# A change to a kernel

A Trainium2 kernel in raw Bass for eight cores. Each change is traced through the code before it is run; then its result is given, and at the end why.

## The inputs

From the reference program:

~~~python
kernel_name = 'mk_seq_postln_d2_jaxref_1024_fb6f44'
~~~

The reference program's inputs, by name, type and shape, before any split over the cores:

~~~text
L0_attn_x: float32 [8, 2048, 1024]
L0_attn_W_aiv: float32 [1024, 3072]
L0_attn_decay_bias: float32 [1024]
L0_attn_W_mix: float32 [1024, 1024]
L0_attn_b_mix: float32 [1024]
L0_ffn_packed_weight: int32 [262144]
L0_ffn_weight_scale: float32 [1]
L0_ffn_bias: float32 [1024]
L1_attn_W_qkv: float32 [1024, 3072]
L1_attn_b_qkv: float32 [3072]
L1_attn_W_out: float32 [1024, 1024]
L1_attn_b_out: float32 [1024]
L1_attn_rel_emb_k: float32 [129, 64]
L1_attn_rel_emb_v: float32 [129, 64]
L1_ffn_wqkv: float32 [2, 1024, 1536]
L1_ffn_q_scale: float32 [2, 64]
L1_ffn_k_scale: float32 [2, 64]
L1_ffn_wo: float32 [2, 512, 1024]
L1_ffn_ln_g: float32 [2, 1024]
L1_ffn_ln_b: float32 [2, 1024]
L1_ffn_w1: float32 [2, 1024, 5460]
L1_ffn_b1: float32 [2, 5460]
L1_ffn_w2: float32 [2, 2730, 1024]
L1_ffn_b2: float32 [2, 1024]
~~~

## The kernel

This version passes the check below. Parts that the changes do not touch are left out, as marked.

~~~python
import math
import numpy as np
from contextlib import ExitStack
import concourse.bass as bass
import concourse.mybir as mybir
from concourse.alu_op_type import AluOpType as OP
F32 = mybir.dt.float32
BF16 = mybir.dt.bfloat16
I32 = mybir.dt.int32
AF = mybir.ActivationFunctionType
AX = mybir.AxisListType
D = 1024
# ... lines 13 to 19 left out
NQB = 4
# ... lines 21 to 26 left out
def blk(nb):
    return slice(nb * 512, (nb + 1) * 512)
# ... lines 29 to 46 left out
def stage_scan(c):
# ... lines 48 to 75 left out
    with ExitStack() as es:
# ... lines 77 to 88 left out
        with nc.Block() as block:
# ... lines 90 to 109 left out
            def _(q):
                def load(j):
                    q.dma_start(out=wj[j % 2], in_=bass.AP(dram["W_aiv"].tensor, j * 128 * 3 * D, [[3 * D, 128], [1, 3 * D]])).then_inc(wav_in[j % 2], 16)
                def ternary(s):
                    q.wait_ge(unp, s + 1)
                    q.tensor_scalar(out=c.wq[:].rearrange("p (d o) -> p d o", d=8)[:, :, 256 * s:256 * (s + 1)],
                                    in0=tern[s % 2].rearrange("p (d r) -> p d r", d=8), scalar1=-1.0, scalar2=None, op0=OP.add).then_inc(wq_ok)
                def weighted(j):
                    q.wait_ge(s_done, j + 1)
                    q.wait_ge(inv_out, j + 1)
                    q.tensor_tensor(out=C[j % 2], in0=C[j % 2], in1=A[j % 2], op=OP.mult).then_inc(w_done)
# ... lines 121 to 168 left out
            def _(q):
# ... lines 170 to 174 left out
                for j in range(NDT):
# ... lines 176 to 182 left out
                    q.drain()
# ... lines 184 to 188 left out
                    q.drain()
                    q.activation(out=b, in_=b, func=AF.Sqrt, scale=-1.0, bias=c.cmisc[:, 0:1]).then_inc(a_root)
# ... lines 191 to 193 left out
                    q.activation(out=a, in_=a, func=AF.Exp, scale=-1.0).then_inc(inv_out)
                    q.activation(out=b, in_=b, func=AF.Exp).then_inc(cd_out)
            @block.vector
            def _(q):
# ... lines 198 to 200 left out
                def signal(j):
                    q.wait_ge(i_sig, j + 1)
                    q.wait_ge(v_mm, j + 1)
                    q.tensor_tensor(out=C[j % 2], in0=psum_of(j, "v")[:, 0:T], in1=C[j % 2], op=OP.mult).then_inc(iv_out)
                    q.wait_ge(a_root, j + 1)
                    q.drain()
                    q.scalar_tensor_tensor(out=C[j % 2], in0=B[j % 2], scalar=1e-4, in1=C[j % 2], op0=OP.max, op1=OP.mult).then_inc(s_done)
                def run_decay(j):
                    q.wait_ge(a_ln, j + 1)
                    q.drain()
                    q.tensor_tensor_scan(out=B[j % 2], data0=mask[:], data1=A[j % 2], initial=0.0, op0=OP.mult, op1=OP.add)
                    q.drain()
                    q.tensor_scalar(out=A[j % 2], in0=B[j % 2], scalar1=LN_TINY, scalar2=None, op0=OP.max).then_inc(l_clip)
                def states(j):
# ... lines 215 to 220 left out
                    q.drain()
                    q.tensor_tensor(out=g3, in0=starts(cd, 63), in1=starts(cs, 63), op=OP.mult)
                    q.tensor_tensor_scan(out=G2[:], data0=G1[:], data1=G1[:], initial=1.0, op0=OP.mult, op1=OP.bypass)
                    q.drain()
                    q.tensor_scalar(out=G1[:], in0=G2[:], scalar1=1e-10, scalar2=None, op0=OP.max)
                    q.drain()
                    q.reciprocal(out=G1[:], in_=G1[:])
                    q.drain()
                    q.tensor_tensor(out=G3[:], in0=G3[:], in1=G1[:], op=OP.mult)
                    q.drain()
                    q.tensor_tensor_scan(out=G3[:], data0=G3[:], data1=G3[:], initial=0.0, op0=OP.add, op1=OP.bypass)
                    q.drain()
                    q.tensor_tensor(out=G2[:], in0=G2[:], in1=G3[:], op=OP.mult)
                    q.drain()
                    v = cs[:, 64:T].rearrange("p (c j) -> p c j", j=64)
                    q.tensor_tensor(out=v, in0=v, in1=bass.AP(G2, 0, [[32, 128], [1, 31], [0, 64]]), op=OP.add)
                    q.drain()
                    if j == 2:
                        q.wait_ge(wq_ok, 4)
                    q.tensor_tensor(out=hb[j], in0=cd, in1=cs, op=OP.mult).then_inc(h_done)
# ... lines 241 to 246 left out
                q.drain()
# ... lines 248 to 266 left out
def row_moments(q, st, mv, sc):
    q.drain()
    q.bn_aggr(out=mv[:], in_=st[:])
    q.drain()
    return q.tensor_scalar(out=sc[:, 2:3], in0=mv[:, 0:1], scalar1=-1.0, scalar2=None, op0=OP.mult)
def row_rates(q, c, mv, sc):
    q.activation(out=sc[:, 3:4], in_=mv[:, 1:2], func=AF.Ln, bias=c.cmisc[:, 1:2])
    q.drain()
    q.activation(out=sc[:, 0:1], in_=sc[:, 3:4], func=AF.Exp, scale=-0.5)
    q.drain()
    q.activation(out=sc[:, 1:2], in_=sc[:, 2:3], func=AF.Identity, scale=sc[:, 0:1])
    q.drain()
def stage_mid(c):
# ... lines 280 to 301 left out
    with ExitStack() as es:
        loc = lambda n, s, d=F32: c.local(es, "m_" + n, s, d)
# ... lines 304 to 323 left out
        with nc.Block() as block:
# ... lines 325 to 384 left out
            def _(q):
                def first(t):
# ... lines 387 to 389 left out
                    q.tensor_tensor(out=x, in0=pA[t % 2], in1=x, op=OP.add).then_inc(r1)
                    q.drain()
# ... lines 392 to 396 left out
                def peaks(t):
# ... lines 398 to 401 left out
                    q.tensor_reduce(out=a[:, 0:1].rearrange("p (a o) -> p a o", a=1), in_=xt[t].rearrange("p (a j) -> p a j", a=1),
                                    axis=AX.X, op=OP.max, apply_absolute_value=True)
                    q.drain()
                    q.tensor_scalar(out=a[:, 1:2], in0=a[:, 0:1], scalar1=1e-5, scalar2=None, op0=OP.max)
                    q.drain()
                    q.reciprocal(out=rq[t % 2][:], in_=a[:, 1:2])
                    q.tensor_scalar(out=dq[t % 3][:], in0=a[:, 1:2], scalar1=wsc[:, 0:1], scalar2=1.0 / 127.0, op0=OP.mult, op1=OP.mult)
                    q.drain()
                    q.tensor_scalar(out=rq[t % 2][:], in0=rq[t % 2][:], scalar1=127.0, scalar2=None, op0=OP.mult).then_inc(peak)
                def second(t):
# ... lines 412 to 414 left out
                    q.scalar_tensor_tensor(out=x, in0=pF, scalar=dq[t % 3][:, 0:1], in1=x, op0=OP.mult, op1=OP.add).then_inc(r2)
                    q.drain()
# ... lines 417 to 431 left out
            def _(q):
                def norm1(t):
                    q.wait_ge(s1, t + 1)
                    row_rates(q, c, mv1[t % 2], sc1[t % 2])
                    q.activation(out=xt[t], in_=xt[t], func=AF.Identity, scale=sc1[t % 2][:, 0:1], bias=sc1[t % 2][:, 1:2]).then_inc(y1)
                def scaled(t):
# ... lines 438 to 440 left out
                    q.activation(out=Uq[:], in_=xt[t], func=AF.Identity, scale=rq[t % 2][:, 0:1], bias=mg[:, 0:1]).then_inc(u_done)
# ... lines 442 to 446 left out
                def norm2(t):
                    q.wait_ge(s2, t + 1)
                    row_rates(q, c, mv2[t % 2], sc2[t % 2])
                    q.activation(out=xt[t], in_=xt[t], func=AF.Identity, scale=sc2[t % 2][:, 0:1], bias=sc2[t % 2][:, 1:2]).then_inc(y2)
# ... lines 451 to 465 left out
            def _(q):
# ... lines 467 to 471 left out
                def mix_bias(t):
                    if t >= 4:
                        q.wait_ge(x_in[t], 16)
                    q.tensor_tensor(out=xt[t], in0=xt[t], in1=c.bmB[:], op=OP.add).then_inc(bm_add)
                def bias(t):
                    q.tensor_tensor(out=xt[t], in0=xt[t], in1=fbB[:], op=OP.add).then_inc(b_add)
# ... lines 478 to 498 left out
def stage_rel_setup(c, VE, tabs):
# ... lines 500 to 512 left out
    tab = c.sem("r_tab")
# ... lines 514 to 520 left out
    with ExitStack() as es:
        loc = lambda n, s, d=BF16: c.local(es, n, s, d)
# ... lines 523 to 545 left out
        with nc.Block() as block:
# ... lines 547 to 585 left out
            def _(q):
                def norm_sum(n):
                    side, d, nb = n // 32, (n % 32) // 4, n % 4
# ... lines 589 to 592 left out
                for n in range(64):
                    side, d8, nb = n // 32, (n % 32) // 4, n % 4
# ... lines 595 to 617 left out
                for n in range(32):
                    tt, half = n // 2, n % 2
# ... lines 620 to 626 left out
            def _(q):
                q.wait_ge(tab, 1)
                for n in range(64):
                    side, d8, nb = n // 32, (n % 32) // 4, n % 4
# ... lines 631 to 633 left out
                    if side == 0:
                        q.activation(out=sqb[n % 2][:], in_=pm[:, blk(nb)], func=AF.Square, bias=bq8[:, d8:d8 + 1], scale=0.125).then_inc(sq)
                    else:
                        q.activation(out=sqb[n % 2][:], in_=pm[:, blk(nb)], func=AF.Square, bias=bqc[:, 8 + d8:9 + d8]).then_inc(sq)
                        if nb == 0 and d8 >= 2:
                            q.wait_ge(out_qk[d8 % 2], 16 * (4 + 2 * (d8 // 2)))
                        q.activation(out=st1[d8 % 2][:, blk(nb)], in_=pm[:, blk(nb)], func=AF.Identity, bias=bkl[:, d8:d8 + 1]).then_inc(ev_a)
# ... lines 641 to 648 left out
            def _(q):
# ... lines 650 to 659 left out
                q.drain()
                q.tensor_copy(out=pekE[0:64, 129:256], in_=pekE[0:64, 128:129].to_broadcast((64, 127))).then_inc(tab)
                q.wait_ge(c.x_part, 128)
                for n in range(64):
                    side, d8, nb = n // 32, (n % 32) // 4, n % 4
                    if side == 0:
# ... lines 666 to 668 left out
                        q.tensor_scalar(out=st0[d8 % 2][:, blk(nb)], in0=pm[:, blk(nb)], scalar1=0.125, scalar2=bq8[:, d8:d8 + 1],
                                        op0=OP.mult, op1=OP.add).then_inc(ev_v)
                    else:
# ... lines 672 to 674 left out
                        q.tensor_scalar(out=st2[d8 % 2][:, blk(nb)], in0=pm[:, blk(nb)], scalar1=bkr[:, d8:d8 + 1],
                                        scalar2=None, op0=OP.add).then_inc(ev_v)
# ... lines 677 to 680 left out
                q.tensor_reduce(out=kmx[:, 0:1].rearrange("p (a o) -> p a o", a=1),
                                in_=pb[64:80, 0:T].rearrange("p (a j) -> p a j", a=1), axis=AX.X, op=OP.max).then_inc(n_fin)
                q.wait_ge(t_sq, 1)
                q.tensor_reduce(out=srow[0:1, 130:131].rearrange("p (a o) -> p a o", a=1),
                                in_=srow[0:1, 0:129].rearrange("p (a j) -> p a j", a=1), axis=AX.X, op=OP.max).then_inc(t_sq)
                q.wait_ge(n_rt, 2)
                q.wait_ge(t_mm, 2)
                q.tensor_tensor(out=kmx[:, 1:2], in0=kmx[:, 0:1], in1=pm[0:16, 256:257], op=OP.add).then_inc(n_fin)
                q.drain()
                q.tensor_scalar(out=MQS, in0=qn, scalar1=kmx[:, 1:2], scalar2=-1.0, op0=OP.mult, op1=OP.mult).then_inc(n_fin)
# ... lines 691 to 693 left out
                q.drain()
                for n in range(32):
                    tt, half = n // 2, n % 2
                    q.wait_ge(v_mm, n + 1)
                    q.tensor_tensor(out=bass.AP(VE[tt], 66 * 8 * half, [[1056, 128], [66, 8], [1, 64]]),
                                    in0=pm[:, blk(n % 4)].rearrange("p (h d) -> p h d", h=8),
                                    in1=bvb[:, blk(half)].rearrange("p (h d) -> p h d", h=8), op=OP.add).then_inc(v_ev)
# ... lines 701 to 703 left out
def stage_rel_heads(c, VE, tabs):
    nc, dram = c.nc, c.dram
    XB, xr, hb, pm, pb = c.XB, c.xr, c.hb, c.pm, c.pb
    identb = c.identb
# ... lines 708 to 712 left out
    sc_mm = c.sem("h_sc")
# ... lines 714 to 738 left out
    with ExitStack() as es:
        loc = lambda n, s, d=BF16: c.local(es, n, s, d)
# ... lines 741 to 767 left out
        with nc.Block() as block:
# ... lines 769 to 809 left out
            def _(q):
# ... lines 811 to 814 left out
                def invert(h):
                    q.wait_ge(c_ev, 4 * h + 4)
                    if h >= 1:
                        q.wait_ge(zi_in, 32 * h)
                    q.dma_start(out=bass.AP(dram["sc_z"].tensor, 0, [[T, 2], [1, T]]), in_=ctxU[h % 2][64:66, :]).then_inc(z_out, 16)
                    q.wait_ge(z_out, 16 * (h + 1))
                    q.dma_start(out=zc[:].rearrange("p (r j) -> p r j", r=2),
                                in_=bass.AP(dram["sc_z"].tensor, 0, [[16, 128], [T, 2], [1, 16]])).then_inc(z_in, 16)
                    q.wait_ge(z_rec, h + 1)
                    q.dma_start(out=bass.AP(dram["sc_zi"].tensor, 0, [[16, 128], [T, 2], [1, 16]]),
                                in_=zr[:].rearrange("p (r j) -> p r j", r=2)).then_inc(zi_out, 16)
                    q.wait_ge(zi_out, 16 * (h + 1))
                    if h >= 1:
                        q.wait_ge(o_done, h)
                    q.dma_start(out=zib[0:64, :], in_=bass.AP(dram["sc_zi"].tensor, 0, [[0, 64], [1, T]])).then_inc(zi_in, 16)
                    q.dma_start(out=lzb, in_=bass.AP(dram["sc_zi"].tensor, T, [[0, 64], [1, T]])).then_inc(zi_in, 16)
                load_head(0)
                for h in range(NH):
                    if h + 1 < NH:
                        if h >= 1:
                            q.wait_ge(sc_mm, 36 * h)
                            q.wait_ge(q_mm, 8 * h)
                        load_head(h + 1)
                    else:
                        q.wait_ge(sc_mm, 36 * h)
# ... lines 840 to 846 left out
            def _(q):
# ... lines 848 to 855 left out
                def band_scores(g):
# ... lines 857 to 860 left out
                    for t in range(4):
                        qt = 4 * qb + t
                        lo, hi = (64 if qt == 0 else 0), (192 if qt == NTT - 1 else 256)
# ... lines 864 to 866 left out
                    m.then_inc(sc_mm)
                def unit_scores(g, s):
# ... lines 869 to 884 left out
                    m.then_inc(sc_mm)
# ... lines 886 to 996 left out
            def _(q):
                for g in range(NG):
                    h, qb = g // NQB, g % NQB
                    near, far = orders[qb]
                    if qb == 0:
                        lo, hi = 64, 1024
                    elif qb == NQB - 1:
                        lo, hi = 0, 960
                    else:
                        lo, hi = 0, 1024
# ... lines 1007 to 1010 left out
                    q.activation(out=Pn[qb][:, lo:hi], in_=SB[(9 * g) % 2][:, lo:hi], func=AF.Exp).then_inc(p_exp)
                    for s in range(1, 9):
                        u = (near + far)[s - 1]
                        n = 9 * g + s
                        q.wait_ge(sc_mm, n + 1)
# ... lines 1016 to 1019 left out
            def _(q):
# ... lines 1021 to 1025 left out
                def add_bias(g):
                    qb = g % NQB
                    lo, hi = (64 if qb == 0 else 0), (960 if qb == NQB - 1 else 1024)
                    q.wait_ge(sc_mm, 9 * g + 1)
                    q.wait_ge(b_in[g % 2], 16 * (g // 2 + 1))
                    sb = SB[(9 * g) % 2]
                    q.tensor_tensor(out=sb[:, lo:hi], in0=sb[:, lo:hi], in1=Bn[g % 2][:, lo:hi], op=OP.add).then_inc(x_add)
                def band_out(g):
# ... lines 1034 to 1039 left out
                    q.tensor_tensor(out=a_diag(g, 4 * qb, 4, 0, 0, 128), in0=tiles4(trp),
                                    in1=bass.AP(low, 0, [[128, 128], [0, 4], [1, 128]]), op=OP.mult)
                    q.tensor_tensor(out=tiles4(Aup[g % 2]), in0=tiles4(trp),
                                    in1=bass.AP(up, 0, [[128, 128], [0, 4], [1, 128]]), op=OP.mult)
# ... lines 1044 to 1052 left out
                def values_out(g):
                    h, qb = g // NQB, g % NQB
                    q.wait_ge(av, g + 1)
                    q.tensor_copy(out=ctxU[h % 2][0:66, blk(qb)], in_=ctx[g % 2]).then_inc(c_ev)
                def invert(h):
                    q.wait_ge(z_in, 16 * (h + 1))
                    if h:
                        q.wait_ge(zi_out, 16 * h)
                    q.reciprocal(out=zr[:, 0:16], in_=zc[:, 0:16])
                    q.drain()
                    q.tensor_tensor(out=zr[:, 16:32], in0=zc[:, 16:32], in1=zr[:, 0:16], op=OP.mult).then_inc(z_rec)
                def normalise(h):
                    q.wait_ge(zi_in, 32 * (h + 1))
                    q.tensor_tensor(out=ctxU[h % 2][0:64, :], in0=ctxU[h % 2][0:64, :], in1=zib[0:64, :], op=OP.mult)
                    q.drain()
                    q.scalar_tensor_tensor(out=hb[h // 2][64 * (h % 2):64 * (h % 2) + 64, :], in0=lzb, scalar=pvZ[64:128, 0:1],
                                           in1=ctxU[h % 2][0:64, :], op0=OP.mult, op1=OP.add).then_inc(o_done)
# ... lines 1070 to 1079 left out
                for g in range(NG + 6):
# ... lines 1081 to 1093 left out
                    if g >= 6 and g % NQB == 2 and (g - 6) // NQB < NH:
                        invert((g - 6) // NQB)
# ... lines 1096 to 1106 left out
def stage_rel_out(c):
# ... lines 1108 to 1121 left out
    with ExitStack() as es:
        loc = lambda n, s, d=F32: c.local(es, "ro_" + n, s, d)
# ... lines 1124 to 1132 left out
        with nc.Block() as block:
# ... lines 1134 to 1144 left out
            def _(q):
                def bias(t):
                    if t == 8:
                        q.wait_ge(x_back, 64)
                    q.tensor_tensor(out=xt[t], in0=xt[t], in1=bB[:], op=OP.add).then_inc(b_add)
# ... lines 1150 to 1164 left out
            def _(q):
# ... lines 1166 to 1173 left out
                def x_transposes(t):
# ... lines 1175 to 1178 left out
                    for d in range(NDT):
                        m = q.matmul((xlo, xhi)[d // 4][t % 2][:, 128 * (d % 4):128 * (d % 4 + 1)], xh[t % 2][:, 128 * d:128 * (d + 1)], c.identb[:],
# ... lines 1181 to 1190 left out
            def _(q):
                def summed(t):
# ... lines 1193 to 1195 left out
                    q.tensor_tensor(out=x, in0=pA[t % 2], in1=x, op=OP.add).then_inc(r_done)
                    q.drain()
# ... lines 1198 to 1214 left out
            def _(q):
                def norm(t):
                    q.wait_ge(s_done, t + 1)
                    row_rates(q, c, mv[t % 2], sc[t % 2])
                    q.activation(out=xt[t], in_=xt[t], func=AF.Identity, scale=sc[t % 2][:, 0:1], bias=sc[t % 2][:, 1:2]).then_inc(y_done)
# ... lines 1220 to 1228 left out
def stage_shift(c):
# ... lines 1230 to 1234 left out
    with ExitStack() as es:
# ... lines 1236 to 1238 left out
        with nc.Block() as block:
# ... lines 1240 to 1247 left out
            def _(q):
                for t in range(NTT):
# ... lines 1250 to 1253 left out
                    for d in range(NDT):
                        m = q.matmul((xlo, xhi)[d // 4][t % 4][:, 128 * (d % 4):128 * (d % 4 + 1)], xh[t % 3][:, 128 * d:128 * (d + 1)], c.identb[:],
# ... lines 1256 to 1273 left out
        loc = lambda n, s, d=BF16: c.local(es, n, s, d)
# ... lines 1275 to 1283 left out
        loc = lambda n, s, d=BF16: c.local(es, P + n, s, d)
# ... lines 1285 to 1299 left out
def stage_qkv_rotary(c, P, L, hsh, u, V, gbc, bbc, b1c):
# ... lines 1301 to 1304 left out
    tab = c.sem(P + "tab")
# ... lines 1306 to 1314 left out
    cosp = c.sem(P + "cosp")
    sinp = c.sem(P + "sinp")
    rsum = c.sem(P + "rsum")
# ... lines 1318 to 1321 left out
    with ExitStack() as es:
        loc = lambda n, s, d=BF16: c.local(es, P + n, s, d)
        T1 = [c.xb[4], c.xb[5]]
# ... lines 1325 to 1329 left out
        rawb = [loc(f"raw{k}", (128, 512)) for k in range(3)]
        sqb = [loc(f"sqb{k}", (128, 512)) for k in range(2)]
        t1 = [loc(f"t1_{k}", (128, 512), F32) for k in range(2)]
        t2 = [loc(f"t2_{k}", (128, 512), F32) for k in range(2)]
# ... lines 1334 to 1339 left out
        def out_tile(n):
            return hb[(4 if n < 16 else 0) + n % 4][:, blk((n // 4) % 4)]
        with nc.Block() as block:
            @block.sync
            def _(q):
                q.dma_start(out=qsc[:], in_=dram["l1f_qk"][128 * L:128 * (L + 1), :]).then_inc(ld, 16)
                q.dma_start(out=rotm[:], in_=dram["c_rot"]).then_inc(rot_in, 16)
                for k, (a, b) in enumerate((("c_cosk", "c_sink"), ("c_cosq", "c_sinq"))):
                    q.dma_start(out=T1[k], in_=dram[a]).then_inc(ld, 16)
# ... lines 1349 to 1353 left out
                    for k in range(22):
                        n = 128 if k < 21 else 42
                        q.dma_start(out=b1c[0:n, 22 * half + k:22 * half + k + 1],
                                    in_=col(dram["l1f_b1"], L * 5460 + half * 2730 + 128 * k, n)).then_inc(c.lay_in, 16)
                q.wait_ge(c.lay_in, 16 * 60 * (L + 1))
# ... lines 1359 to 1371 stand in the diff
                    q.wait_ge(raw, n + 1)
                    if n >= 2:
                        q.wait_ge(sinp, n - 1)
                    q.matmul(rps[n % 2], rotm[:], rawb[n % 3][:], start=True, stop=True).then_inc(rot)
                def norm_sum(n):
# ... lines 1377 to 1380 left out
                def spread_inv(m, d):
                    if d == 0:
                        q.wait_ge(hilo, m + 1)
                    if m or d:
                        q.wait_ge(done, 4 * m + d)
                    q.matmul(sps, c.sel8h[0:8, 128 * d:128 * (d + 1)], ih[m % 2][:], start=True, stop=False)
                    q.matmul(sps, c.sel8h[0:8, 128 * d:128 * (d + 1)], il[m % 2][:], start=False, stop=True).then_inc(spread)
                q.wait_ge(rot_in, 16)
                for n in range(32):
                    side, nb, d4 = n // 16, (n // 4) % 4, n % 4
                    if n % 16 == 0:
                        q.wait_ge(c.wqk_in[side], 64 * (L + 1))
                    if n >= 4:
                        q.wait_ge(sq, n - 3)
                    for d in range(NDT):
# ... lines 1396 to 1406 stand in the diff
                for tt in range(NTT):
                    if tt < 4:
                        q.wait_ge(sq, 29 + tt)
                    else:
                        q.wait_ge(v_ev, tt - 3)
                    for d in range(NDT):
                        t = q.matmul(pm[:, blk(tt % 4)], hsh[d][:, tt * 128:(tt + 1) * 128], wv[:, d * 512:(d + 1) * 512],
                                     start=(d == 0), stop=(d == NDT - 1))
                    t.then_inc(v_mm)
                    if tt < 6:
                        spread_inv((26 + tt) // 4, (26 + tt) % 4)
            @block.scalar
            def _(q):
                def invert(m):
                    q.wait_ge(nrow, m + 1)
                    q.activation(out=nr[:], in_=nr[:], func=AF.Ln, scale=65536.0)
                    q.drain()
                    if m:
# ... lines 1425 to 1430 stand in the diff
                        q.wait_ge(rot, n - 2)
                    q.activation(out=rawb[n % 3][:], in_=pm[:, blk(n % 4)], func=AF.Copy).then_inc(raw)
# ... lines 1433 to 1440 stand in the diff
                    q.activation(out=V[tt].rearrange("p (h e) -> p h e", e=65)[:, :, 0:64],
                                 in_=pm[:, blk(tt % 4)].rearrange("p (h e) -> p h e", e=64), func=AF.Copy).then_inc(v_ev)
            @block.vector
            def _(q):
                def clip(m):
                    q.wait_ge(nsum, 4 * m + 4)
                    if m:
                        q.wait_ge(inv, m)
                    q.tensor_scalar(out=nr[:], in0=nps, scalar1=1e-24, scalar2=None, op0=OP.max).then_inc(nrow)
                def split(m):
                    q.wait_ge(inv, m + 1)
                    if m >= 2:
                        q.wait_ge(spread, 4 * (m - 1))
                    q.tensor_copy(out=ih[m % 2][:], in_=nr[:])
                    q.drain()
                    q.tensor_tensor(out=il[m % 2][:], in0=nr[:], in1=ih[m % 2][:], op=OP.subtract).then_inc(hilo)
# ... lines 1457 to 1468 stand in the diff
                    q.tensor_scalar(out=T1[k], in0=T1[k], scalar1=qsc[:, 2 * k:2 * k + 1], scalar2=f, op0=OP.mult, op1=OP.mult)
                    t = q.tensor_scalar(out=T2[k], in0=T2[k], scalar1=qsc[:, 2 * k + 1:2 * k + 2], scalar2=f, op0=OP.mult, op1=OP.mult)
                t.then_inc(tab)
# ... lines 1472 to 1486 stand in the diff
    identb = c.identb
    sc_mm = c.sem(P + "asc")
    sc_min = c.sem(P + "amin")
    p_exp = c.sem(P + "aexp")
# ... lines 1491 to 1495 left out
    o_tr = c.sem(P + "aotr")
    o_out = c.sem(P + "aoout")
    NS = NTT * LH3
    def tiles(n):
# ... lines 1500 to 1513 stand in the diff
        ob = [loc(f"ob{k}", (128, 512)) for k in range(2)]
        S = [pm[:, 0:1024], pm[:, 1024:2048]]
        tp = [pb[:, 0:512].bitcast(BF16), pb[:, 512:1024].bitcast(BF16)]
        op = [pb[:, 1024:1284], pb[:, 1536:1796]]
        def wait_pt(q, n):
            if on_vector(n):
                q.wait_ge(pt_v, vec_done(n))
# ... lines 1521 to 1523 left out
        for n in range(NS + 8):
            if 2 <= n < NS + 2:
# ... lines 1526 to 1528 left out
        turn = {t: k for k, t in enumerate(turns)}
# ... lines 1530 to 1536 left out
        with nc.Block() as block:
            @block.tensor
            def _(q):
                def scores(n):
                    tt, h = n // LH3, n % LH3
                    r0 = 64 * (h % 2)
                    ks = tiles(n)
                    if n >= 2:
# ... lines 1545 to 1562 stand in the diff
                    wait_turn(q, k)
                    for i in range(len(tiles(n))):
                        t = q.matmul(tp[k % 2][:, 128 * i:128 * (i + 1)], Pb[n % 3][:, 128 * i:128 * (i + 1)], identb[:],
                                     is_transpose=True, start=True, stop=True)
                    t.then_inc(p_tr)
                def values(n):
                    tt, h = n // LH3, n % LH3
                    ks = tiles(n)
# ... lines 1571 to 1574 left out
                    for i, kt in enumerate(ks):
                        t = q.matmul(op[half % 2][:, 65 * (h % 4):65 * (h % 4) + 65], PT[n % 3][:, 128 * i:128 * (i + 1)],
                                     V[kt][:, 65 * h:65 * h + 65], start=(i == 0), stop=(i == len(ks) - 1))
                    t.then_inc(av)
                def out_transposes(tt):
                    q.wait_ge(o_ev, 2 * tt + 2)
                    k = turn["o", tt]
                    wait_turn(q, k)
                    for d in range(4):
                        t = q.matmul(tp[k % 2][:, 128 * d:128 * (d + 1)],
                                     ob[tt % 2][:, 128 * d:128 * (d + 1)], identb[:], is_transpose=True, start=True, stop=True)
                    t.then_inc(o_tr)
                for n in range(NS + 8):
                    if n < NS:
                        scores(n)
                    if 2 <= n < NS + 2:
                        transposes(n - 2)
                    if 4 <= n < NS + 4:
                        values(n - 4)
                    if n >= 14 and n % LH3 == 6:
                        out_transposes((n - 14) // LH3)
            @block.vector
            def _(q):
                def least(n):
                    w = 128 * len(tiles(n))
# ... lines 1600 to 1607 stand in the diff
                    if n >= 3:
                        q.wait_ge(av, n - 2)
                    q.tensor_copy(out=PT[n % 3][:, 0:w], in_=tp[turn["p", n] % 2][:, 0:w]).then_inc(pt_v)
                def o_norm(half):
                    q.wait_ge(av, 4 * half + 4)
# ... lines 1613 to 1615 left out
                    q.reciprocal(out=ri[half % 2][:].rearrange("p (h e) -> p h e", e=1), in_=o4[:, :, 64:65])
                    q.drain()
                    q.tensor_tensor(out=ob[(half // 2) % 2][:, 256 * (half % 2):256 * (half % 2) + 256].rearrange("p (h e) -> p h e", e=64),
                                    in0=o4[:, :, 0:64], in1=bass.AP(ri[half % 2], 0, [[4, 128], [1, 4], [0, 64]]), op=OP.mult).then_inc(o_ev)
                def o_store(tt):
# ... lines 1621 to 1631 stand in the diff
                        o_store((n - 16) // LH3)
            @block.scalar
            def _(q):
                def expo(n):
                    w = 128 * len(tiles(n))
                    q.wait_ge(sc_min, n + 1)
                    if n >= 3:
                        q.wait_ge(p_tr, n - 2)
                    q.activation(out=Pb[n % 3][:, 0:w], in_=S[n % 2][:, 0:w], func=AF.Exp, scale=-1.0,
                                 bias=mn[:, n % 4:n % 4 + 1]).then_inc(p_exp)
                def pt_out(n):
                    w = 128 * len(tiles(n))
                    q.wait_ge(p_tr, n + 1)
                    if n >= 3:
# ... lines 1646 to 1655 stand in the diff
                    q.dma_start(out=wo[d], in_=bass.AP(c.dram["l1f_wo"].tensor, L * 512 * 1024 + d * 128 * 1024,
                                                          [[1024, 128], [1, 1024]])).then_inc(wo_in, 16)
def load_w1(q, c, L, k, wb, w1_in):
    M = 128 if k < 21 else 42
    q.dma_start(out=wb[k % 2][:, 0:16 * M], in_=bass.AP(c.dram["l1f_w1"].tensor, L * D * 5460 + k * 128 * 2048,
                                                        [[16 * M, 128], [1, 16 * M]])).then_inc(w1_in[k % 2], 16)
def stage_wo_norm(c, P, L, hsh, gbc, bbc, wo, wo_in, wb, w1_in):
# ... lines 1663 to 1673 left out
    with ExitStack() as es:
        loc = lambda n, s, d=BF16: c.local(es, P + n, s, d)
# ... lines 1676 to 1682 left out
        with nc.Block() as block:
# ... lines 1684 to 1698 left out
            def _(q):
# ... lines 1700 to 1707 left out
                def transposes(t):
# ... lines 1709 to 1712 left out
                    for d in range(NDT):
                        o = 256 * d + 128 * (t % 2)
                        m = q.matmul(htp[(t // 2) % 2][:, o:o + 128], hn[t % 3][:, 128 * d:128 * (d + 1)], c.identb[:],
# ... lines 1716 to 1724 left out
            def _(q):
                def summed(t):
                    q.wait_ge(mm, t + 1)
                    q.tensor_tensor(out=xt[t], in0=pA[t % 2], in1=xt[t], op=OP.add).then_inc(r_done)
                    q.drain()
# ... lines 1730 to 1736 left out
                def out(p):
                    q.wait_ge(tr, 2 * p + 2)
                    for d in range(4, 8):
                        m = q.tensor_scalar(out=hsh[d][:, 256 * p:256 * (p + 1)], in0=htp[p % 2][:, 256 * d:256 * (d + 1)],
                                            scalar1=gbc[:, d:d + 1], scalar2=bbc[:, d:d + 1], op0=OP.mult, op1=OP.add)
# ... lines 1742 to 1751 left out
            def _(q):
                def norm(t):
# ... lines 1754 to 1757 left out
                    q.activation(out=hn[t % 3][:, 0:512], in_=xt[t][:, 0:512], func=AF.Identity,
                                 scale=sc[t % 2][:, 0:1], bias=sc[t % 2][:, 1:2]).then_inc(n_done)
                    q.activation(out=hn[t % 3][:, 512:1024], in_=hs[t % 3][:], func=AF.Identity,
                                 scale=sc[t % 2][:, 0:1], bias=sc[t % 2][:, 1:2]).then_inc(n_done)
                def out(p):
                    q.wait_ge(tr, 2 * p + 2)
                    for d in range(4):
                        m = q.activation(out=hsh[d][:, 256 * p:256 * (p + 1)], in_=htp[p % 2][:, 256 * d:256 * (d + 1)],
                                         func=AF.Identity, scale=gbc[:, d:d + 1], bias=bbc[:, d:d + 1])
# ... lines 1767 to 1773 left out
def stage_ffn(c, P, L, hsh, b1c, wb, w1_in):
# ... lines 1775 to 1791 left out
    with ExitStack() as es:
        loc = lambda n, s, d=BF16: c.local(es, P + n, s, d)
# ... lines 1794 to 1800 left out
        bank = [pm[:, blk(k)] for k in range(4)] + [pb[:, blk(k)] for k in range(4)]
        NS = 2 * NTT
# ... lines 1803 to 1811 left out
        with nc.Block() as block:
            @block.gpsimd
            def _(q):
# ... lines 1815 to 1820 left out
                def add_staged(t):
                    if L == 0:
                        q.tensor_tensor(out=xt[t], in0=xt[t], in1=stg, op=OP.add).then_inc(b_add)
                    else:
                        q.wait_ge(y_in, 16 * (t + 1))
                        q.tensor_tensor(out=xt[t], in0=xt[t], in1=stg, op=OP.add).then_inc(b_add)
                load_w2(0, 0, NA, w2a_in)
                q.wait_ge(b_in, 16)
                for k in range(2, NHT3):
# ... lines 1830 to 1834 left out
                    else:
                        if k == 2:
                            for t in range(NTT):
                                m = q.tensor_tensor(out=xt[t], in0=xt[t], in1=stg, op=OP.add)
# ... lines 1839 to 1856 left out
            def _(q):
                for k in range(NHT3):
# ... lines 1859 to 1863 left out
                    for nb in range(NB):
                        for d in range(8):
                            t = q.matmul(pm[0:M, blk(nb)], w[:, d * M:(d + 1) * M], hsh[d][:, blk(nb)],
# ... lines 1867 to 1870 left out
                    for nb in range(NB):
                        for d in range(8):
                            t = q.matmul(pb[0:M, blk(nb)], w[:, (8 + d) * M:(9 + d) * M], hsh[d][:, blk(nb)],
# ... lines 1874 to 1889 left out
                for n in range(8, NS):
# ... lines 1891 to 1896 left out
            def _(q):
                for k in range(NHT3):
# ... lines 1899 to 1902 left out
                    for nb in range(NB):
                        t = q.activation(out=gg[k][0:M, blk(nb)], in_=pm[0:M, blk(nb)], func=AF.Gelu, bias=b1c[0:M, 22 + k:23 + k])
                    t.then_inc(g_act)
                if L == 1:
                    for t in range(NTT):
                        q.wait_ge(s_done, t + 1)
                        row_rates(q, c, mv[t % 2], sc[t % 2])
                        q.activation(out=xt[t], in_=xt[t], func=AF.Identity, scale=sc[t % 2][:, 0:1], bias=sc[t % 2][:, 1:2]).then_inc(y_done)
            @block.vector
            def _(q):
                for k in range(NHT3):
# ... lines 1914 to 1916 left out
                    q.scalar_tensor_tensor(out=gg[k][0:M, 0:T], in0=pb[0:M, 0:T], scalar=b1c[0:M, k:k + 1],
                                           in1=gg[k][0:M, 0:T], op0=OP.add, op1=OP.mult).then_inc(a_out)
                q.wait_ge(b_add, NTT + L)
                for n in range(NS):
# ... lines 1921 to 1923 left out
                    q.tensor_tensor(out=x, in0=bank[n % 8], in1=x, op=OP.add).then_inc(o_out)
                    if L == 1 and half == 1:
                        q.drain()
# ... lines 1927 to 1931 left out
def _mk_selq():
    import ml_dtypes
    s = np.zeros((128, 128), dtype=np.float32)
    for d in range(8):
        for h in range(16):
            if h // 2 == d:
                r0 = 64 * (h % 2)
                s[r0:r0 + 64, 16 * d + h] = 1.0
    return s.astype(ml_dtypes.bfloat16)
def _mk_b3_consts():
# ... lines 1942 to 1947 left out
    freqs = np.concatenate([fh, fh], axis=1)
# ... lines 1949 to 1951 left out
    scale = np.concatenate([sh, sh], axis=1)
    cosq = (np.cos(freqs) * scale).T.astype(np.float32)
    sinq = (np.sin(freqs) * scale).T.astype(np.float32)
    cosk = (np.cos(freqs) / scale).T.astype(np.float32)
    sink = (np.sin(freqs) / scale).T.astype(np.float32)
# ... lines 1957 to 1984 left out
def build_program():
# ... lines 1986 to 1988 left out
    with es:
# ... lines 1990 to 2058 left out
        lo = np.arange(128)[:, None] <= np.arange(128)[None, :]
        consts["c_low"] = lo.astype(ml_dtypes.bfloat16)
        consts["c_up"] = (~lo).astype(ml_dtypes.bfloat16)
        consts["c_zeros"] = np.zeros((128,), dtype=np.float32)
        consts.update(_mk_b3_consts())
        c.X = c.keep("X", (128, NTT * D))
        c.xt = [c.X[:, D * t:D * (t + 1)] for t in range(NTT)]
        c.xr = [c.X[:, T * j:T * (j + 1)] for j in range(NDT)]
# ... lines 2067 to 2071 left out
        c.identb = c.keep("identb", (128, 128), BF16)
# ... lines 2073 to 2080 left out
        c.cnL = c.keep("cnL", (128, 128), BF16)
        c.cnR = c.keep("cnR", (128, 128), BF16)
        c.pm = es.enter_context(nc.psum_tensor("pm", [128, T], F32))
# ... lines 2084 to 2094 left out
        with ExitStack() as er:
# ... lines 2096 to 2105 left out
            c.end_of_block()
            c.U = c.local(er, "u", (128, NDT * T), BF16)
            stage_rel_out(c)
            c.end_of_block()
            stage_layer(c, 0)
# ... lines 2111 to 2116 stand in the diff
    for L in range(2):
        v = w1[L].reshape(8, 128, 2, 2730)[:, :, ::-1]
        for k in range(22):
            out.append(v[:, :, :, 128 * k:128 * (k + 1)].transpose(1, 2, 0, 3).reshape(-1))
    return np.concatenate(out)
def kernel(**inputs):
# ... lines 2123 to 2125 left out
    ks = np.asarray(inputs["L1_ffn_k_scale"], f32)
    wqkv = np.asarray(inputs["L1_ffn_wqkv"], f32)
    common = {
# ... lines 2129 to 2144 left out
        "l1f_qk": np.ascontiguousarray(np.stack([np.tile(v, (1, 2)) for v in (ks, np.roll(ks, 32, 1), qs, np.roll(qs, 32, 1))], axis=-1)).reshape(256, 4),
# ... lines 2146 to 2162 left out
    return np.stack([np.asarray(res.results[b]["y"], f32) for b in range(8)], axis=0)
~~~

## The check

Each version is built for the chip and then run in the instruction-level simulator with its race detector on. The run must end, and the outputs must be finite and agree with the reference within bounds. A version can fail by a data race, a semaphore race, a deadlock, NaN or inf, wrong values, a read of memory that it has not written, or a refusal by the build. The simulator fills memory that was never written with NaN and refuses most reads of bytes that still belong to an earlier tile.

## Change 1, to the kernel above

~~~diff
--- before.py
+++ after.py
@@ -1359,13 +1359,19 @@
             @block.gpsimd
             def _(q):
                 q.dma_start(out=wv[:], in_=bass.AP(dram["l1f_wv"].tensor, L * 128 * 4096, [[4096, 128], [1, 4096]])).then_inc(wv_in, 16)
-                q.wait_ge(tab, 1)
-                for n in range(32):
+                def straight(n):
                     nb = (n // 4) % 4
                     q.wait_ge(raw, n + 1)
+                    q.tensor_tensor(out=t1[n % 2][:], in0=rawb[n % 3][:], in1=T1[n // 16][:, blk(nb)], op=OP.mult).then_inc(cosp)
+                def both(n):
+                    q.wait_ge(sinp, n + 1)
+                    q.tensor_tensor(out=out_tile(n), in0=t1[n % 2][:], in1=t2[n % 2][:], op=OP.add).then_inc(rsum)
+                q.wait_ge(tab, 1)
+                for n in range(34):
                     if n >= 2:
-                        q.wait_ge(rsum, n - 1)
-                    q.tensor_tensor(out=t1[n % 2][:], in0=rawb[n % 3][:], in1=T1[n // 16][:, blk(nb)], op=OP.mult).then_inc(cosp)
+                        both(n - 2)
+                    if n < 32:
+                        straight(n)
             @block.tensor
             def _(q):
                 def rotate(n):
@@ -1396,11 +1402,11 @@
                         t = q.matmul(pm[:, blk(n % 4)], w2[side][d4][:, d * 128:(d + 1) * 128], hsh[d][:, blk(nb)],
                                      start=(d == 0), stop=(d == NDT - 1))
                     t.then_inc(mm)
+                    if n >= 6:
+                        spread_inv((n - 6) // 4, (n - 6) % 4)
                     if n:
                         rotate(n - 1)
                         norm_sum(n - 1)
-                    if n >= 6:
-                        spread_inv((n - 6) // 4, (n - 6) % 4)
                 rotate(31)
                 norm_sum(31)
                 q.wait_ge(wv_in, 16)
@@ -1425,6 +1431,8 @@
                         q.wait_ge(hilo, m)
                     q.activation(out=nr[:], in_=nr[:], func=AF.Exp, scale=-0.5, bias=c.cmisc[0:8, 2:3]).then_inc(inv)
                 for n in range(32):
+                    if n >= 5 and n % 4 == 1:
+                        invert((n - 5) // 4)
                     q.wait_ge(mm, n + 1)
                     if n >= 3:
                         q.wait_ge(cosp, n - 2)
@@ -1433,8 +1441,6 @@
                     if n >= 2:
                         q.wait_ge(nsum, n - 1)
                     q.activation(out=sqb[n % 2][:], in_=pm[:, blk(n % 4)], func=AF.Square).then_inc(sq)
-                    if n >= 5 and n % 4 == 1:
-                        invert((n - 5) // 4)
                 invert(7)
                 for tt in range(NTT):
                     q.wait_ge(v_mm, tt + 1)
@@ -1457,12 +1463,12 @@
                 def turn(n):
                     nb = (n // 4) % 4
                     q.wait_ge(rot, n + 1)
+                    if n >= 2:
+                        q.wait_ge(rsum, n - 1)
                     q.tensor_tensor(out=t2[n % 2][:], in0=rps[n % 2], in1=T2[n // 16][:, blk(nb)], op=OP.mult).then_inc(sinp)
-                    q.wait_ge(cosp, n + 1)
-                    q.drain()
-                    q.tensor_tensor(out=out_tile(n), in0=t1[n % 2][:], in1=t2[n % 2][:], op=OP.add).then_inc(rsum)
                 def scale(n):
                     q.wait_ge(spread, n + 1)
+                    q.wait_ge(rsum, n + 1)
                     q.tensor_tensor(out=out_tile(n), in0=out_tile(n), in1=sps, op=OP.mult).then_inc(done)
                 q.wait_ge(ld, 80)
                 for k, f in ((0, 1.0), (1, -8.0)):
@@ -1472,15 +1478,15 @@
                 for tt in range(NTT):
                     q.memset(V[tt].rearrange("p (h e) -> p h e", e=65)[:, :, 64:65], 1.0)
                 q.drain()
-                for n in range(38):
-                    if n < 32:
-                        turn(n)
-                        if n % 4 == 3:
-                            clip(n // 4)
-                    if 5 <= n < 37 and n % 4 == 1:
-                        split((n - 5) // 4)
+                for n in range(1, 38):
+                    if n >= 6 and n % 4 == 2:
+                        split((n - 6) // 4)
                     if n >= 6:
                         scale(n - 6)
+                    if n < 33:
+                        turn(n - 1)
+                        if n % 4 == 0:
+                            clip(n // 4 - 1)
 def stage_window_attention(c, P, L, V, wo, wo_in):
     nc = c.nc
     XB, hb, pm, pb = c.XB, c.hb, c.pm, c.pb
@@ -1500,14 +1506,15 @@
         tt = n // LH3
         return list(range(max(0, tt - 4), tt + 1))
     def on_vector(n):
-        return n % 3 == 0
+        return n % 5 in (1, 3)
     def vec_done(n):
-        return n // 3 + 1
+        return sum(on_vector(i) for i in range(n + 1))
     def act_done(n):
-        return n + 1 - (n // 3 + 1)
+        return n + 1 - vec_done(n)
     with ExitStack() as es:
         loc = lambda n, s, d=BF16: c.local(es, P + n, s, d)
         mn = loc("mn", (128, 4), F32)
+        cn = loc("cn", (128, 640))
         Pb = [loc(f"Pb{k}", (128, 640)) for k in range(3)]
         PT = [loc(f"PT{k}", (128, 640)) for k in range(3)]
         ri = [loc(f"ri{k}", (128, 4), F32) for k in range(2)]
@@ -1545,18 +1552,10 @@
                         q.wait_ge(p_exp, n - 1)
                     lq = hb[h // 2][r0:r0 + 64, 128 * tt:128 * (tt + 1)]
                     kk = hb[4 + h // 2]
-                    s = S[n % 2]
-                    w = 128 * len(ks)
-                    if tt >= 4:
-                        q.matmul(s[:, 0:128], lq, kk[r0:r0 + 64, 128 * ks[0]:128 * ks[0] + 128], start=True, stop=False)
-                        q.matmul(s[:, 0:128], identb[:], c.cnL[:], start=False, stop=True)
-                        lo = 128
-                    else:
-                        lo = 0
-                    if w - 128 > lo:
-                        q.matmul(s[:, lo:w - 128], lq, kk[r0:r0 + 64, 128 * ks[0] + lo:128 * tt], start=True, stop=True)
-                    q.matmul(s[:, w - 128:w], lq, kk[r0:r0 + 64, 128 * tt:128 * (tt + 1)], start=True, stop=False)
-                    q.matmul(s[:, w - 128:w], identb[:], c.cnR[:], start=False, stop=True).then_inc(sc_mm)
+                    for lo, hi in ((0, min(128 * len(ks), 512)), (512, 128 * len(ks))):
+                        if hi > lo:
+                            t = q.matmul(S[n % 2][:, lo:hi], lq, kk[r0:r0 + 64, 128 * ks[0] + lo:128 * ks[0] + hi], start=True, stop=True)
+                    t.then_inc(sc_mm)
                 def transposes(n):
                     q.wait_ge(p_exp, n + 1)
                     k = turn["p", n]
@@ -1600,8 +1599,8 @@
                     q.wait_ge(sc_mm, n + 1)
                     if n >= 4:
                         q.wait_ge(p_exp, n - 3)
-                    q.tensor_reduce(out=mn[:, n % 4:n % 4 + 1].rearrange("p (a o) -> p a o", a=1),
-                                    in_=S[n % 2][:, 0:w].rearrange("p (a j) -> p a j", a=1), axis=AX.X, op=OP.min).then_inc(sc_min)
+                    q.tensor_tensor_reduce(out=S[n % 2][:, 0:w], in0=S[n % 2][:, 0:w], in1=cn[:, 640 - w:640], scale=1.0, scalar=1e30,
+                                           op0=OP.add, op1=OP.min, accum_out=mn[:, n % 4:n % 4 + 1]).then_inc(sc_min)
                 def pt_out(n):
                     w = 128 * len(tiles(n))
                     q.wait_ge(p_tr, n + 1)
@@ -1621,11 +1620,15 @@
                     q.wait_ge(o_tr, tt + 1)
                     q.tensor_copy(out=XB[:, 4 * T:8 * T].rearrange("p (d t) -> p d t", d=4)[:, :, 128 * tt:128 * (tt + 1)],
                                   in_=tp[turn["o", tt] % 2][:, 0:512].rearrange("p (d t) -> p d t", d=4)).then_inc(o_out)
+                q.memset(cn[:, 128:512], 0.0)
+                q.tensor_copy(out=cn[:, 0:128], in_=c.cnL[:])
+                q.tensor_copy(out=cn[:, 512:640], in_=c.cnR[:])
+                q.drain()
                 for n in range(NS + 10):
+                    if 3 <= n < NS + 3 and on_vector(n - 3):
+                        pt_out(n - 3)
                     if n < NS:
                         least(n)
-                    if 3 <= n < NS + 3 and on_vector(n - 3):
-                        pt_out(n - 3)
                     if n >= 9 and (n - 9) % 4 == 0 and (n - 9) // 4 < NS // 4:
                         o_norm((n - 9) // 4)
                     if n >= 16 and n % LH3 == 0 and (n - 16) // LH3 < NTT:
@@ -1646,10 +1649,10 @@
                         q.wait_ge(av, n - 2)
                     q.activation(out=PT[n % 3][:, 0:w], in_=tp[turn["p", n] % 2][:, 0:w], func=AF.Copy).then_inc(pt_a)
                 for n in range(NS + 3):
+                    if n >= 3 and not on_vector(n - 3):
+                        pt_out(n - 3)
                     if n < NS:
                         expo(n)
-                    if n >= 3 and not on_vector(n - 3):
-                        pt_out(n - 3)
             @block.gpsimd
             def _(q):
                 for d in range(4):
@@ -2111,6 +2114,7 @@
             c.end_of_block()
             stage_shift(c)
             stage_layer(c, 1)
+    mybir.codegen_inst_isa_subclasses(nc)
     return nc, consts
 def w1_rows(w1):
     out = []
~~~

### Trace

1. Diff inventory, in order.
 - Rotary gpsimd: `straight(n)` writes `t1[n % 2]` (cosp). New `both(n)` adds `t1` and `t2` into `out_tile(n)` (rsum). The loop has 34 trips.
 - Rotary tensor: `spread_inv` moves ahead of `rotate`/`norm_sum`.
 - Rotary scalar: `invert` moves to the head of trips 5, 9, ..., 29.
 - Rotary vector: `turn` loses its add, its cosp wait and its drain, and gains an rsum wait. `scale` gains an rsum wait. The loop becomes 1..37, with split and scale before turn and clip.
 - Attention: `on_vector`, `vec_done` and `act_done` change. New `cn` is (128, 640) bf16. Mask matmuls go. `least` becomes `tensor_tensor_reduce` in place on `S`. `pt_out` moves before `least`/`expo`.
 - `build_program`: `mybir.codegen_inst_isa_subclasses(nc)` is added.

2. Does a reused `t2` slot lose data? `turn(2)` writes `t2[0]` after `rsum >= 1`, which `both(0)` raises after reading `t2[0]`. `turn(31)` waits for 30, which is `both(29)`. Closed by `q.wait_ge(rsum, n - 1)`. In the other direction, `both(n)` waits `sinp >= n + 1`, the increment of `turn(n)`.

3. `out_tile` was written and scaled on vector; now gpsimd writes it. `scale(n)` waits `rsum >= n + 1`, so the add has completed. The 32 tiles are distinct: hb 4..7 for n < 16, then hb 0..3, each with four blocks. No later `both` hits a scaled tile.

4. Does `both(n)` see `t1` from `straight(n)`? Gpsimd order is straight(n), both(n-1), straight(n+1), both(n). The removed `q.wait_ge(cosp, n + 1)` has no replacement here. `sinp` n+1 comes from turn(n), from rot, from raw n+1, from cosp n-2, so no semaphore carries straight(n) to both(n). Only the queue of one engine does. The Trainium skill (GPSIMD Engine Reference) says consecutive Pool instructions are no barrier between cores, and that core k serves partitions 16k to 16k+15 of every instruction and starts N+1 when it finishes its share of N. The hazard it names is reading partitions written by a different core. Both ops are elementwise over the same 128 partitions with matching starts, so each core reads its own output, with two whole instructions between. On the chip this closes. How strictly the detector treats a same-engine read on this queue is not shown, so residual risk stays.

5. `t1` reuse: straight(n+2) follows both(n) on the same cores, and each core finishes its read share first. `rawb[n % 3]` is refilled at n after cosp n-2 and rot n-2, which cover straight(n-3) and rotate(n-3).

6. Vector trips without the old drain. `split` keeps its own drain. `clip(m)` writes `nr` after inv m, and the split(m-1) read at trip 4m+2 is covered by a chain: its hilo m is waited by spread_inv(m-1,0), whose spread scale(4m-4) waits for in that same trip, before clip(m) at trip 4m+4. `scale` reads `sps` after spread, and the next spread waits done. No vector-to-vector read is left unordered.

7. Rotary deadlock, group 0. PE trip 4 does rotate(3) and norm_sum(3). Vector trip 4 does turn(3) and clip(0) (nsum 4). Scalar trip 5 starts with invert(0) (nrow 1). Vector trip 6 does split(0) (inv 1). PE trip 6 does mm(6), spread_inv(0,0) (hilo 1), rotate(5). Before split(0), vector needs only turn(4), which is rotate(4) in PE trip 5. No cycle.
 Middle trip n = 18: PE spread index 12 waits hilo 4 and done 12. scale(11) is in vector trip 17, reached after turn(15) in trip 16. invert(3) is at the head of scalar trip 17 and needs clip(3), trip 16, and norm_sum(15), PE trip 16.
 Tail: vector trip 32 does scale(26), needing spread 27, issued by PE at tt=0 after rotate(31). rotate(31) waits sinp 30, which is turn(29) in trip 30. Then come turn(31), clip(7), invert(7), split(7) at trip 34, and PE tt=2 waits hilo 8. For their `pm` bank PE tt 0..3 wait only sq up to 32, so v_ev is not needed yet. Closed.
 Gpsimd: both(n-2) needs turn(n-2), whose own wait is both(n-4). Trip 33 issues both(31).

8. Counts in attention: on_vector holds for 1, 3, 6, 8, 11, 13. vec_done(1)=1, vec_done(3)=2, vec_done(6)=3; act_done(0)=1, act_done(2)=2, act_done(4)=3, act_done(5)=4. They match queue order on each engine. `PT[n % 3]` is guarded by av n-2 on both engines. The body of `wait_turn` is left out, so its use of these helpers is unseen.

9. Attention order. Vector trip n: pt_out(n-3) needs transposes(n-3), in PE trip n-1, which follows scores(n-1) (p_exp n-2, i.e. expo(n-3)). All are earlier trips. Scalar is alike: pt_out(n-3), then expo(n) on sc_min n+1. With an out transpose: PE trip 14 out_transposes(0) needs o_ev 2 (o_norm(1), vector trip 13) and the older slot, pt_out(11), at the head of vector trip 14. PE trip 16 transposes(14) needs o_store(0), vector trip 16 after least(16), whose scores(16) precede it on PE. Last trips NS..NS+2 still drain pt_out. No cycle.

10. Scores banks: `S[0]` is pm 0:1024 and `S[1]` is 1024:2048. The split (0,512),(512,640) keeps each matmul in one 2 KiB bank, start and stop both True. For tt < 4 the second range is empty, so `t` is the first matmul. For tt >= 4 the second covers key tile tt. Full coverage.

11. Mask: w = 640 uses cn 0:640, i.e. cnL, zeros, cnR. w = 128 uses 512:640 = cnR. w = 512 uses 128:640, zeros then cnR. These equal the removed identity matmuls. All 640 columns are written, then `q.drain()`, before the first `least`. Only vector reads cn.

12. `tensor_tensor_reduce`: in0 is PSUM fp32, in1 SBUF bf16, so just one PSUM tensor input; the PSUM output is fp32, a 4-byte dtype. The accumulator goes to `mn`, guarded by p_exp n-3. Start 1e30 with min gives the row minimum, and key tile tt always holds unmasked scores. In place with equal patterns on a PSUM operand rules out the two-port mode. Scalar reads S after sc_min; PE overwrites after p_exp n-1. Does a bank conflict arise? Vector, scalar and PE hold one S half each in turn, so no. The builder's lowering of this instruction is unseen; the added codegen call plainly serves it.

13. Space: cn adds 1280 bytes per partition; the total cannot be formed from the printed lines.

14. Weighing: counts, banks, values and cycles all close. The riskiest new access is both(n) reading `t1`, ordered only by the gpsimd queue on the same cores. If anything fails it is a race there, met on every schedule. A build refusal of the fused reduce comes second. The forecast is a pass with moderate confidence.

Verdict before the run: it passes the check (chance of passing: 66 in 100).

### Result

The version failed with a data race.

~~~text
RaceCondition: Single-core race (core 0)
READ(l0_t1_0) without proper synchronization with prior op WRITE(l0_t1_0) which is Pool instruction #314, but this READ is only synchronized with Pool instructions through #312.
Prior Instruction I-16662 :  PL TensorTensor out=[dt.float32@l0_t1_0_set:[[512, 128], [1, 512]]] in=[dt.bfloat16@l0_raw0_set:[[512, 128], [1, 512]], dt.bfloat16@xb_set+8192:[[16384, 128], [1, 512]]] op=AluOpType.mult  update:S[l0_cosp]++1
Current Instruction I-16666 :  PL TensorTensor out=[dt.bfloat16@hb_set+8192:[[16384, 128], [1, 512]]] in=[dt.float32@l0_t1_0_set:[[512, 128], [1, 512]], dt.float32@l0_t2_0_set:[[512, 128], [1, 512]]] op=AluOpType.add  update:S[l0_rsum]++1
~~~

## Trying a fix

Step 4 named this gap and wrongly closed it: the WRITE, Pool #314, is straight(0) into l0_t1_0; the READ is both(0), synchronized only through #312. both(n) must wait for cosp n + 1. Step 5 left the reverse reuse to the queue, so straight(n) regains its deleted rsum wait.

~~~diff
--- before.py
+++ after.py
@@ -1363,7 +1363,10 @@
                     nb = (n // 4) % 4
                     q.wait_ge(raw, n + 1)
+                    if n >= 2:
+                        q.wait_ge(rsum, n - 1)
                     q.tensor_tensor(out=t1[n % 2][:], in0=rawb[n % 3][:], in1=T1[n // 16][:, blk(nb)], op=OP.mult).then_inc(cosp)
                 def both(n):
                     q.wait_ge(sinp, n + 1)
+                    q.wait_ge(cosp, n + 1)
                     q.tensor_tensor(out=out_tile(n), in0=t1[n % 2][:], in1=t2[n % 2][:], op=OP.add).then_inc(rsum)
                 q.wait_ge(tab, 1)
~~~

The cosp wait orders straight(n) before both(n); the rsum wait orders both(n-2) before straight(n) rewrites the slot. Both counts come from instructions earlier on the Pool queue, so neither wait can close a cycle, and no space is added. The first fault may have hidden another in the attention part: the fused reduce in place on PSUM, or the unseen body of wait_turn. A pass is likelier than not. Chance of passing: 80 in 100.

The patched version passed the check.

The run bears out that the `cosp` wait and the `rsum` wait together clear the race, with the attention edits left in; the patched version was not run on a chip. The `cosp` wait cures the reported read. The `rsum` wait was not tested alone, so its need is not proven. Step 4 closed the gap for the chip only and left the detector as a risk, so "wrongly closed it" above says too much. It gives up the overlap of `both(n - 2)` with `straight(n)` on gpsimd. The split of the work and the new loop orders stay.

## Why change 1 failed

The rule comes from the message: Pool program order does not order a Pool read after a Pool write. The read needs a wait that is ordered after the write's completion, directly or through a chain of waits, or an explicit drain between the two. `sinp` cannot stand in for it, because `turn(n)` follows `rot` and `raw`, and neither depends on `straight(n)`.

In the kernel before the change, the add ran on vector behind `q.wait_ge(cosp, n + 1)`, and gpsimd waited for `rsum` before refilling `t1`. The change dropped both waits.

On a chip: both operands start at partition 0 and span 128, so each core reads what it wrote, and the cross-core hazard in the Trainium skill (GPSIMD Engine Reference) is absent. No run shows whether the unpatched order would give wrong values there.

The trace in hindsight. Step 4 had the place and the missing edge: "no semaphore carries straight(n) to both(n)". It then wrote "On the chip this closes" and left the detector as "residual risk". The check runs that detector, and the `q.drain()` calls between dependent vector operations in the passing kernel were a sign that queue order is not relied on.

Step 4's "two whole instructions between" is also wrong for n = 0, where only straight(1) lies between, and for n = 31, where only both(30) does.

Step 5 closed the overwrite of `t1` by the same core argument, though `straight(n)` follows `both(n - 2)` directly and the removed `q.wait_ge(rsum, n - 1)` was its order. Whether the detector would have reported that pair was not run.

Step 14 ranked this race first, "met on every schedule", with a build refusal second, yet forecast a pass. The attention steps found no second fault, and the patched version keeps those edits and passes.

To carry over. When a producer and its consumer are moved onto the same gpsimd queue, look for an explicit drain between them or a wait before the read that counts the producer's completion, directly or through a chain of other waits, and check what orders the reader before the buffer is refilled. Matching partitions remove the cross-core hazard but not the detector's demand for a wait or an explicit drain before the read.
